# A change to a kernel

A Trainium2 kernel in Tile for eight cores. Each change is traced through the code before it is run; then its result is given, and at the end why.

## The inputs

From the reference program:

~~~python
kernel_name = 'mk_conv_seq_d2_conv_nchw512_r4_beae93'
~~~

The reference program's inputs, by name, type and shape, before any split over the cores:

~~~text
x: bfloat16 [16, 128, 32, 32]
L0_conv_norm_w: bfloat16 [128]
L0_conv_norm_b: bfloat16 [128]
L0_conv_qkv_w: bfloat16 [384, 128]
L0_conv_qkv_b: bfloat16 [384]
L0_conv_proj_w: bfloat16 [128, 128]
L0_conv_proj_b: bfloat16 [128]
L1_conv_norm1_w: bfloat16 [1, 128, 1, 1]
L1_conv_conv_w: bfloat16 [128, 128]
L1_conv_conv_b: bfloat16 [128]
L1_conv_norm2_w: bfloat16 [1, 128, 1, 1]
L1_conv_ffn_w1: bfloat16 [512, 128]
L1_conv_ffn_b1: bfloat16 [512]
L1_conv_ffn_w2: bfloat16 [128, 512]
L1_conv_ffn_b2: bfloat16 [128]
~~~

## The kernel

This version passes the check below.

~~~python
import concourse.bass as bass
import concourse.tile as tile
from concourse import mybir
from concourse.libnrt import (
    PhysicalAddress,
    get_dma_mask_from_physical,
    logical_to_physical_core_id,
)
F32 = mybir.dt.float32
BF16 = mybir.dt.bfloat16
I32 = mybir.dt.int32
ACTF = mybir.ActivationFunctionType
ALU = mybir.AluOpType
ET = mybir.EngineType
C = 128
L = 1024
NIMG = 2
BLOCKS = [(0, 0, 512), (0, 512, 512), (1, 0, 256), (1, 512, 512), (1, 256, 256)]
NB = len(BLOCKS)
NMID = 3
MCOLS = [sum(w for _, _, w in BLOCKS[:b]) for b in range(NMID + 1)]
PIECES = [[(c, 256) for c in range(0, w, 256)] for _, _, w in BLOCKS]
LAG = 2
UG = 3
TAIL = (
    "3A 0E 4U 4V 4N 0e 4O 4n 3B 3b 4L 1E 0F 0S 3C 4l 1e 0G 0T 4R 2E 1F 3D 1S 4r 4A 1G 3E 4B 1T 4b 2F 2S 3e 4C 3F 4D 3S 3G 3T 4E 4F 4S"
)
WARM = (8, 1, 2)
MID_WARM = (3, 4)
WARM_COLS = {False: 768, True: 256}
SAFE = 82944.0
def input_shard_spec():
    return {"x": (("core_a", "core_b", "hbm"), None, None, None)}
def kernel(tc, ins, outs):
    nc = tc.nc
    ins = {k: v[tuple(slice(None) for _ in v.shape)] for k, v in ins.items()}
    out = outs[0][:, :, :, :]
    out_v = out.rearrange("(r i) c h w -> i c r (h w)", i=NIMG)
    x_v = ins["x"].rearrange("i c h w -> i c (h w)")
    from contextlib import ExitStack
    with ExitStack() as es:
        cst = es.enter_context(tc.tile_pool(name="cst", bufs=1))
        stg = es.enter_context(tc.tile_pool(name="stg", bufs=1))
        ppool = es.enter_context(tc.tile_pool(name="pp", bufs=6))
        wk = es.enter_context(tc.tile_pool(name="wk", bufs=2))
        wl = es.enter_context(tc.tile_pool(name="wl", bufs=1))
        fb = es.enter_context(tc.tile_pool(name="fb", bufs=2))
        ps_m = es.enter_context(
            tc.tile_pool(name="ps_m", bufs=2, space=bass.MemoryType.PSUM)
        )
        s_scope = es.enter_context(ExitStack())
        ps_s = [
            s_scope.enter_context(
                tc.tile_pool(name=f"ps_s{a}", bufs=1, space=bass.MemoryType.PSUM)
            )
            for a in range(2)
        ]
        tail = {}
        turn = {"s": 0, "e": 0}
        def in_turn(kind, pools):
            turn[kind] += 1
            return pools[(turn[kind] - 1) % len(pools)]
        def misc(shape=(C, 512), dt=F32):
            if tail:
                tail["n"] += 1
                if tail["n"] % 3 == 0:
                    return tail["t"].tile(list(shape), dt, name="misc", tag="t")
            return ps_m.tile(list(shape), dt, name="misc", tag="m")
        def stile():
            return in_turn("s", ps_s).tile([C, UG * 512], F32, name="sps", tag="s")
        parts = [(b, k) for b in range(NB) for k in range(len(PIECES[b]))]
        sem_of = {p: a for a, p in enumerate(parts)}
        recv = {(b, k): stg.tile([C, 8, PIECES[b][k][1]], BF16, name=f"recv{b}{k}") for b, k in parts}
        ysb = {(b, k): stg.tile([C, PIECES[b][k][1]], BF16, name=f"ysb{b}{k}") for b, k in parts}
        cc = es.enter_context(
            tc.collective(
                replica_groups=[list(range(8))],
                shared_outs=[r[:] for r in recv.values()],
                sems=len(parts),
            )
        )
        ms = tc.manual_schedule(engines={ET.PE, ET.Activation, ET.DVE, ET.Pool})
        es.enter_context(ms)
        xs = [cst.tile([C, L], BF16, name=f"x{i}") for i in range(NIMG)]
        nc.sync.dma_start(out=xs[0][:, 0:512], in_=x_v[0, :, 0:512])
        nc.scalar.dma_start(out=xs[0][:, 512:1024], in_=x_v[0, :, 512:1024])
        qw_nat = cst.tile([C, 3, C], BF16, name="qw_nat")
        nc.sync.dma_start(
            out=qw_nat[:], in_=ins["L0_conv_qkv_w"].rearrange("(t p) c -> p t c", p=C)
        )
        NV = 11
        vecs = cst.tile([NV, C], BF16, name="vecs")
        vec_srcs = [
            ins["L0_conv_norm_w"],
            ins["L0_conv_norm_b"],
            ins["L0_conv_proj_b"],
            ins["L1_conv_conv_b"],
            ins["L1_conv_ffn_b2"],
            ins["L1_conv_norm1_w"].rearrange("a c h w -> (a c h w)"),
            ins["L1_conv_norm2_w"].rearrange("a c h w -> (a c h w)"),
        ]
        qb_row = cst.tile([1, 3 * C], BF16, name="qb_row")
        nc.scalar.dma_start(out=vecs[0:1, :], in_=vec_srcs[0][None, :])
        nc.sync.dma_start(out=vecs[1:2, :], in_=vec_srcs[1][None, :])
        nc.scalar.dma_start(out=qb_row[:], in_=ins["L0_conv_qkv_b"][None, :])
        nc.scalar.preload_act_table_set("exp_and_others")
        nc.sync.dma_start(out=xs[1][:], in_=x_v[1])
        for i in range(2, 7):
            nc.sync.dma_start(out=vecs[i : i + 1, :], in_=vec_srcs[i][None, :])
        nc.sync.dma_start(
            out=vecs[7:11, :], in_=ins["L1_conv_ffn_b1"].rearrange("(t c) -> t c", c=C)
        )
        pw_nat = cst.tile([C, C], BF16, name="pw_nat")
        nc.sync.dma_start(out=pw_nat[:], in_=ins["L0_conv_proj_w"])
        cw_nat = cst.tile([C, C], BF16, name="cw_nat")
        nc.sync.dma_start(out=cw_nat[:], in_=ins["L1_conv_conv_w"])
        w1_nat = cst.tile([C, 4, C], BF16, name="w1_nat")
        nc.sync.dma_start(
            out=w1_nat[:], in_=ins["L1_conv_ffn_w1"].rearrange("(t p) c -> p t c", p=C)
        )
        w2_nat = cst.tile([C, 4 * C], BF16, name="w2_nat")
        nc.sync.dma_start(out=w2_nat[:], in_=ins["L1_conv_ffn_w2"])
        ident = cst.tile([C, C], BF16, name="ident")
        identf = cst.tile([C, C], F32, name="identf")
        nc.gpsimd.memset(identf[:], 0.0)
        nc.gpsimd.affine_select(
            out=identf[:], in_=identf[:], compare_op=ALU.not_equal, fill=1.0, base=0,
            pattern=[[-1, C]], channel_multiplier=1,
        )
        neg_half = cst.tile([C, 8], F32, name="neg_half")
        nc.gpsimd.memset(neg_half[:], -0.5)
        vT = [[cst.tile([C, 4, 8, 32], BF16, name=f"vT{i}{h}") for h in range(2)] for i in range(NIMG)]
        pw_pad = cst.tile([C, 8, 32], BF16, name="pw_pad")
        mneg = cst.tile([C, 4, 4, 32], BF16, name="mneg")
        for h in range(2):
            nc.gpsimd.memset(vT[0][h][:, :, :, 16:32], 1.0)
        nc.gpsimd.memset(mneg[:], 0.0)
        nc.gpsimd.memset(pw_pad[:], 0.0)
        ones_b = cst.tile([C, C], BF16, name="ones_b")
        nc.vector.memset(ones_b[:], 1.0)
        junk = cst.tile([C, 512], BF16, name="junk")
        nc.vector.memset(junk[:], 0.0)
        mean_col = cst.tile([C, 1], BF16, name="mean_col")
        nc.vector.memset(mean_col[:], 1.0 / C)
        wqT = cst.tile([C, 8, 32], BF16, name="wqT")
        wkT = cst.tile([C, 8, 32], BF16, name="wkT")
        wvT = cst.tile([C, 8, 16], BF16, name="wvT")
        nc.vector.memset(wqT[:], 0.0)
        nc.vector.memset(wkT[:], 0.0)
        brow = cst.tile([1, 3, 8, 32], BF16, name="brow")
        nc.vector.memset(brow[:], 0.0)
        nc.vector.memset(brow[:, 1, :, 16:17], 1.0)
        nc.vector.tensor_copy(ident[:], identf[:])
        gsum = cst.tile([C, 32], F32, name="gsum")
        nc.vector.tensor_reduce(
            out=gsum[:], in_=identf[:].rearrange("p (g k) -> p g k", k=4),
            axis=mybir.AxisListType.X, op=ALU.add,
        )
        gmat = cst.tile([C, 32, 4], F32, name="gmat")
        nc.vector.tensor_scalar(
            out=gmat[:], in0=gsum[:, :, None].to_broadcast([C, 32, 4]),
            scalar1=0.25, scalar2=None, op0=ALU.mult,
        )
        hid = [[cst.tile([C, 512], BF16, name=f"hid{i}{h}") for h in range(2)] for i in range(NIMG)]
        qT = [
            [[cst.tile([C, 512], BF16, name=f"q{i}{g}{h}") for h in range(2)] for g in range(2)]
            for i in range(NIMG)
        ]
        kT = [
            [[cst.tile([C, 512], BF16, name=f"k{i}{g}{h}") for h in range(2)] for g in range(2)]
            for i in range(NIMG)
        ]
        vcol = cst.tile([C, NV], F32, name="vcol")
        bcol = cst.tile([C, 6], F32, name="bcol")
        bvb = cst.tile([C, 2], BF16, name="bvb")
        pbias = cst.tile([C, 1], F32, name="pbias")
        pwT = cst.tile([C, 2, C], BF16, name="pwT")
        cwT = cst.tile([C, C], BF16, name="cwT")
        w1T = cst.tile([C, 4 * C], BF16, name="w1T")
        w2T = cst.tile([C, 4, C], BF16, name="w2T")
        dsel = cst.tile([C, 4], BF16, name="dsel")
        hsel = cst.tile([C, 4], BF16, name="hsel")
        hselh = cst.tile([C, 4], F32, name="hselh")
        NW, NBB, PB, CB, B2, N1W, N2W, B1 = range(8)
        gnt = {}
        def gn_stats(i, h):
            if h == 0:
                gnt[i] = cst.tile([C, 2, 6], F32, name=f"bnst{i}")
            nc.vector.bn_stats(
                out=gnt[i][:, h, :], in_=xs[i][:, 512 * h : 512 * h + 512]
            )
        def gn_mm(i):
            st = gnt[i]
            mv = wk.tile([C, 2], F32, name="mv", tag="mv")
            nc.vector.bn_aggr(out=mv[:], in_=st[:].rearrange("p a b -> p (a b)"))
            nc.vector.scalar_tensor_tensor(
                out=mv[:, 1:2], in0=mv[:, 0:1], scalar=mv[:, 0:1], in1=mv[:, 1:2],
                op0=ALU.mult, op1=ALU.add,
            )
            gnt[i] = mv
        def gn_mm2(i):
            st2 = gnt[i]
            gps = misc((C, 2))
            nc.tensor.matmul(
                gps[:], lhsT=gmat[:].rearrange("p g k -> p (g k)"), rhs=st2[:],
                start=True, stop=True,
            )
            gm = wk.tile([C, 5], F32, name="gm", tag="gm")
            nc.vector.tensor_copy(gm[:, 0:1], gps[:, 0:1])
            nc.vector.tensor_scalar(
                out=gm[:, 2:3], in0=gps[:, 0:1], scalar1=-1.0, scalar2=None, op0=ALU.mult
            )
            nc.vector.tensor_scalar(
                out=gm[:, 1:2], in0=gps[:, 1:2], scalar1=1e-5, scalar2=None, op0=ALU.add
            )
            nc.vector.scalar_tensor_tensor(
                out=gm[:, 3:4], in0=gm[:, 0:1], scalar=gm[:, 2:3], in1=gm[:, 1:2],
                op0=ALU.mult, op1=ALU.add,
            )
            rs = wk.tile([C, 3], F32, name="rs", tag="rs")
            nc.gpsimd.tensor_tensor(
                out=rs[:, 0:1], in0=gm[:, 3:4], in1=neg_half[:, 0:1], op=ALU.pow
            )
            gnt[i] = (gm, rs)
        def gn_mw(i):
            gm, rs = gnt[i]
            nc.vector.tensor_tensor(
                out=gm[:, 4:5], in0=gm[:, 0:1], in1=vcol[:, NW : NW + 1], op=ALU.mult
            )
        def gn_scale(i):
            gm, rs = gnt[i]
            nc.vector.tensor_tensor(
                out=rs[:, 1:2], in0=rs[:, 0:1], in1=vcol[:, NW : NW + 1], op=ALU.mult
            )
            nc.vector.scalar_tensor_tensor(
                out=rs[:, 2:3], in0=rs[:, 0:1], scalar=gm[:, 4:5],
                in1=vcol[:, NBB : NBB + 1], op0=ALU.mult, op1=ALU.subtract,
            )
            for h in range(2):
                nc.vector.tensor_scalar(
                    out=hid[i][h][:],
                    in0=xs[i][:, 512 * h : 512 * h + 512],
                    scalar1=rs[:, 1:2], scalar2=rs[:, 2:3],
                    op0=ALU.mult, op1=ALU.subtract,
                )
                if (i, h) == (0, 0):
                    nc.vector.tensor_copy(bcol[:], sa[:, 128:134])
        def qk_mm(dst_ps, i, s, g, h):
            w = (wqT, wkT)[s]
            nc.tensor.matmul(
                dst_ps,
                lhsT=w[:, 4 * g : 4 * g + 4, :].rearrange("c h k -> c (h k)"),
                rhs=hid[i][h][:], start=True, stop=True,
            )
        def qk_evac(src_ps, i, s, g, h, act=False, cols=slice(0, 512)):
            dst = (qT, kT)[s][i][g][h][:, cols]
            src_ps = src_ps[:, cols]
            bias = bcol[:, 2 * s + g : 2 * s + g + 1]
            if act:
                nc.scalar.activation(out=dst, in_=src_ps, func=ACTF.Identity, bias=bias)
            else:
                nc.vector.tensor_scalar(
                    out=dst, in0=src_ps, scalar1=bias, scalar2=None, op0=ALU.add,
                )
        def warm_up(sp, cols):
            nc.tensor.matmul(
                sp[:, 0:cols], lhsT=ones_b[:], rhs=junk[:, 0:cols],
                start=True, stop=True,
            )
        wt = stile()
        for r in range(WARM[0]):
            warm_up(wt, 512)
        gn_stats(0, 0)
        gn_stats(0, 1)
        gn_mm(0)
        gn_mm2(0)
        warm_up(wt, 512)
        st = stile()
        tp = st[:, 0:192].bitcast(BF16)
        sa = st[:, 512:1024]
        vps = st[:, 1024:1040].bitcast(BF16)
        nc.tensor.transpose(vps[:, 0:2], vecs[0:2, :], ident[0:2, 0:2])
        for t in range(3):
            nc.tensor.transpose(tp[:, C * t : C * t + C], qw_nat[:, t, :], ident[:])
        tpv = tp.rearrange("c (h k) -> c h k", k=48)
        nc.vector.tensor_copy(vcol[:, 0:2], vps[:, 0:2])
        nc.vector.tensor_copy(wqT[:, :, 0:16], tpv[:, :, 0:16])
        gn_mw(0)
        nc.vector.tensor_copy(wkT[:, :, 0:16], tpv[:, :, 16:32])
        qbv = qb_row[:].rearrange("p (h s k) -> p s h k", s=3, k=16)
        nc.scalar.activation(out=brow[:, :, :, 0:16], in_=qbv, func=ACTF.Copy)
        for s in range(3):
            for g in range(2):
                nc.tensor.matmul(
                    sa[:, 128 + 2 * s + g : 128 + 2 * s + g + 1],
                    lhsT=brow[:, s, 4 * g : 4 * g + 4, :].rearrange("p h k -> p (h k)"),
                    rhs=ones_b[0:1, 0:1],
                    start=True, stop=True,
                )
        for r in range(WARM[1]):
            warm_up(wt, 512)
        gn_scale(0)
        sb = misc()
        sc = misc()
        for c, dst in ((0, sb[:, 0:256]), (256, st[:, 1280:1536])):
            nc.tensor.matmul(
                dst, lhsT=wqT[:, 0:4, :].rearrange("c h k -> c (h k)"),
                rhs=hid[0][0][:, c : c + 256], start=True, stop=True,
            )
        qk_mm(sc[:], 0, 1, 0, 0)
        for r in range(WARM[2]):
            warm_up(wt, 512)
        qk_evac(st[:, 1024:1536], 0, 0, 0, 0, act=True, cols=slice(256, 512))
        qk_evac(sb, 0, 0, 0, 0, cols=slice(0, 256))
        qk_evac(sc, 0, 1, 0, 0, act=True, cols=slice(0, 128))
        nc.vector.tensor_copy(wvT[:], tpv[:, :, 32:48])
        nc.vector.tensor_reduce(
            out=hselh[:], in_=identf[:].rearrange("p (j k) -> p j k", k=32),
            axis=mybir.AxisListType.X, op=ALU.add,
        )
        nc.vector.tensor_copy(hsel[:], hselh[:])
        nc.vector.tensor_copy(
            dsel[:], identf[:].rearrange("p (j k) -> p j k", k=32)[:, :, 16]
        )
        qk_evac(sc, 0, 1, 0, 0, cols=slice(128, 512))
        def f_qk(i, s, g, h):
            ps = misc()
            qk_mm(ps[:], i, s, g, h)
            qk_evac(ps, i, s, g, h)
        def f_v(i, half):
            ps = misc()
            for t in range(4):
                nc.tensor.matmul(
                    ps[:, 128 * t : 128 * t + 128],
                    lhsT=hid[i][half][:, 128 * t : 128 * t + 128],
                    rhs=wvT[:].rearrange("c h k -> c (h k)"),
                    start=True, stop=True,
                )
            nc.vector.tensor_copy(
                vT[i][half][:, :, :, 0:16],
                ps[:].rearrange("p (s h k) -> p s h k", s=4, h=8),
            )
        flag = [cst.tile([1, 1], I32, name=f"flag{i}") for i in range(3)]
        sqt = {}
        def f_square(i, s, g, h):
            src = (qT, kT)[s][i][g][h]
            t = wk.tile([C, 512], BF16, name="sq", tag=f"sq{s}{g}{h}", bufs=1)
            nc.vector.tensor_tensor(out=t[:], in0=src[:], in1=src[:], op=ALU.mult)
            sqt[(i, s, g, h)] = t
        kmax = [cst.tile([1, 1], F32, name=f"kmax{i}") for i in range(NIMG)]
        def f_norm(i, halves, keys):
            q = [(i, 0, g, h) for g in range(2) for h in halves]
            k = [(i, 1, g, h) for g in range(2) for h in range(2)] if keys else []
            mc = wk.tile([C, 2], BF16, name="mc", tag="mc")
            for tiles in [q + k] if len(q + k) < 7 else [q, k]:
                ps = misc((C, 16 * len(tiles)))
                for a, tl in enumerate(tiles):
                    for t in range(4):
                        nc.tensor.matmul(
                            ps[:, 16 * a + 4 * t : 16 * a + 4 * t + 4],
                            lhsT=sqt[tl][:, 128 * t : 128 * t + 128],
                            rhs=hsel[:], start=True, stop=True,
                        )
                for c, part in enumerate((q, k)):
                    if part and part[0] in tiles:
                        a = 16 * tiles.index(part[0])
                        nc.vector.tensor_reduce(
                            out=mc[:, c : c + 1], in_=ps[:, a : a + 16 * len(part)],
                            axis=mybir.AxisListType.X, op=ALU.max,
                        )
                if tiles is not k and len(q + k) > 6:
                    yield 1
            yield mc
        def f_flag2(fl, i, mc, keys):
            n = 1 + keys
            ps = misc((1, n, C))
            for s in range(n):
                nc.tensor.matmul(
                    ps[:, s, :], lhsT=mc[:, s : s + 1], rhs=ident[:],
                    start=True, stop=True,
                )
            m2 = wk.tile([1, 2], F32, name="m2", tag="m2")
            nc.vector.tensor_reduce(
                out=m2[:, 0:n], in_=ps[:], axis=mybir.AxisListType.X, op=ALU.max,
            )
            if keys:
                nc.vector.tensor_copy(kmax[i][:], m2[:, 1:2])
            nc.vector.tensor_scalar(
                out=fl[:], in0=m2[:, 0:1], scalar1=kmax[i][:], scalar2=SAFE,
                op0=ALU.mult, op1=ALU.is_le,
            )
        def gen_pro0():
            f_v(0, 0)
            yield 0
            f_qk(0, 1, 0, 1)
            yield 1
            f_qk(0, 0, 1, 0)
            f_square(0, 0, 0, 0)
            f_square(0, 1, 0, 0)
            yield 1
            f_qk(0, 1, 1, 0)
            f_square(0, 1, 0, 1)
            f_square(0, 0, 1, 0)
            yield 1
            f_qk(0, 1, 1, 1)
            f_square(0, 1, 1, 0)
            yield 1
            f_v(0, 1)
            f_square(0, 1, 1, 1)
            yield 1
            (mc,) = f_norm(0, [0], True)
            yield 1
            f_flag2(flag[0], 0, mc, True)
            yield 1
            f_qk(0, 0, 0, 1)
            yield 1
            f_qk(0, 0, 1, 1)
            f_square(0, 0, 0, 1)
            yield 1
            f_square(0, 0, 1, 1)
            yield 2
            (mc,) = f_norm(0, [1], False)
            yield 1
            f_flag2(flag[2], 0, mc, False)
        def gen_w():
            vp = misc((C, 16), BF16)
            nc.tensor.transpose(vp[:, 0:NV], vecs[0:NV, :], ident[0:NV, 0:NV])
            nc.vector.tensor_copy(vcol[:, 2:NV], vp[:, 2:NV])
            nc.vector.tensor_copy(
                pw_pad[:, :, 0:16], pw_nat[:].rearrange("o (h k) -> o h k", k=16)
            )
            yield 1
            pp = misc((C, 2, C), BF16)
            for g in range(2):
                nc.tensor.transpose(
                    pp[:, g, :],
                    pw_pad[:, 4 * g : 4 * g + 4, :].rearrange("o h k -> o (h k)"),
                    ident[:],
                )
            nc.vector.tensor_copy(pwT[:], pp[:])
            nc.vector.tensor_copy(bvb[:], bcol[:, 4:6])
            yield 2
            pb = misc((C, 1))
            for g in range(2):
                nc.tensor.matmul(
                    pb[:], lhsT=pwT[:, g, :], rhs=bvb[:, g : g + 1],
                    start=(g == 0), stop=(g == 1),
                )
            nc.vector.tensor_tensor(
                out=pbias[:], in0=pb[:], in1=vcol[:, PB : PB + 1], op=ALU.add
            )
            yield 1
            cp = misc((C, C), BF16)
            nc.tensor.transpose(cp[:], cw_nat[:], ident[:])
            nc.vector.tensor_copy(cwT[:], cp[:])
            yield 1
            wp = misc((C, 4, C), BF16)
            for t in range(4):
                nc.tensor.transpose(wp[:, t, :], w1_nat[:, t, :], ident[:])
            nc.vector.tensor_scalar(
                out=w1T[:], in0=wp[:].rearrange("c t h -> c (t h)"),
                scalar1=vcol[:, N2W : N2W + 1], scalar2=None, op0=ALU.mult,
            )
            yield 1
            wp2 = misc((C, 4, C), BF16)
            for t in range(4):
                nc.tensor.transpose(wp2[:, t, :], w2_nat[:, C * t : C * t + C], ident[:])
            nc.vector.tensor_copy(w2T[:], wp2[:])
        def gen_img1():
            for h in range(2):
                nc.gpsimd.memset(vT[1][h][:, :, :, 16:32], 1.0)
            gn_stats(1, 0)
            gn_stats(1, 1)
            yield 1
            gn_mm(1)
            yield 1
            gn_mm2(1)
            yield 2
            gn_mw(1)
            gn_scale(1)
            yield 2
            for g in range(2):
                for s in range(2):
                    for h in range(2):
                        f_qk(1, s, g, h)
                        yield 1
                        f_square(1, s, g, h)
                f_v(1, g)
                yield 1
            yield 1
            for mc in f_norm(1, [0, 1], True):
                yield 1
            f_flag2(flag[1], 1, mc, True)
        def put_max(i, parts, sp):
            for g, hf in parts:
                mxs = fb.tile([C, 4, 4, 2], F32, name="mxs", tag="mxs")
                for j in range(4):
                    rows = slice(32 * j, 32 * j + 32)
                    for tt in range(4):
                        for h in range(2):
                            nc.tensor.matmul(
                                sp[:], lhsT=qT[i][g][hf][rows, 128 * tt : 128 * tt + 128],
                                rhs=kT[i][g][h][rows, :], start=True, stop=True,
                            )
                            nc.vector.tensor_reduce(
                                out=mxs[:, tt, j, h : h + 1], in_=sp[:],
                                axis=mybir.AxisListType.X, op=ALU.max,
                            )
                nc.vector.tensor_reduce(
                    out=mneg[:, :, :, 16], in_=mxs[:], axis=mybir.AxisListType.X,
                    op=ALU.max,
                )
                nc.vector.tensor_scalar(
                    out=mneg[:, :, :, 16], in0=mneg[:, :, :, 16], scalar1=-1.0,
                    scalar2=None, op0=ALU.mult,
                )
                for tt in range(4):
                    nc.tensor.matmul(
                        sp[:, 128 * tt : 128 * tt + 128],
                        lhsT=mneg[:, tt].rearrange("p h k -> p (h k)"),
                        rhs=ident[:], start=True, stop=True,
                    )
                qs = qT[i][g][hf][:]
                nc.vector.tensor_tensor(out=qs, in0=sp[:], in1=qs, op=ALU.add)
        def unless_safe(fl, engines):
            safe = nc.values_load(
                fl[:], engines=engines, min_val=0, max_val=1,
                skip_runtime_bounds_check_because="result of a comparison",
            )
            return tc.If(safe == 0, preferred_fallthrough_block=False)
        an_t = {}
        def gen_norm(b, g, pv):
            w = BLOCKS[b][2]
            nt = w // C
            pvs = wk.tile([C, 512], BF16, name="pvs", tag="pvs")
            nc.vector.tensor_copy(pvs[:, 0:w], pv[:, 0:w])
            yield -1
            dps = misc((C, 4, 4))
            for t in range(nt):
                nc.tensor.matmul(
                    dps[:, t, :], lhsT=pvs[:, C * t : C * t + C], rhs=dsel[:],
                    start=True, stop=True,
                )
            rt = wk.tile([C, 4, 4], F32, name="rt", tag="rt")
            nc.vector.reciprocal(rt[:, 0:nt], dps[:, 0:nt])
            rx = wk.tile([C, 4, 4, 32], BF16, name="rx", tag="rx")
            nc.gpsimd.tensor_copy(
                rx[:, 0:nt], rt[:, 0:nt, :, None].to_broadcast([C, nt, 4, 32])
            )
            yield 1
            rb = misc()
            for t in range(nt):
                nc.tensor.matmul(
                    rb[:, C * t : C * t + C],
                    lhsT=rx[:, t].rearrange("p j k -> p (j k)"),
                    rhs=ident[:], start=True, stop=True,
                )
            an = wk.tile([C, 512], BF16, name=f"an{g}", tag=f"an{g}", bufs=4)
            nc.vector.tensor_tensor(
                out=an[:, 0:w], in0=pvs[:, 0:w], in1=rb[:, 0:w], op=ALU.mult
            )
            an_t[(b, g)] = an
            if g == 1:
                yield 1
        def rms(b, src, nm, wcol=None):
            w = BLOCKS[b][2]
            nt = w // C
            sq = wk.tile([C, 512], BF16, name="rsq", tag="rsq")
            yield "cut"
            nc.vector.tensor_tensor(out=sq[:, 0:w], in0=src[:], in1=src[:], op=ALU.mult)
            yield -2
            mp = misc((C, 4))
            for t in range(nt):
                nc.tensor.matmul(
                    mp[:, t : t + 1], lhsT=sq[:, C * t : C * t + C], rhs=mean_col[:],
                    start=True, stop=True,
                )
            me = wk.tile([C, 4], F32, name="me", tag="me")
            nc.vector.tensor_scalar(
                out=me[:, 0:nt], in0=mp[:, 0:nt], scalar1=1e-8, scalar2=None, op0=ALU.add
            )
            rr = wk.tile([C, 4], BF16, name="rr", tag="rr")
            nc.gpsimd.tensor_tensor(
                out=rr[:, 0:nt], in0=me[:, 0:nt], in1=neg_half[:, 0:nt], op=ALU.pow
            )
            yield 1
            rb = misc()
            for t in range(nt):
                nc.tensor.matmul(
                    rb[:, C * t : C * t + C],
                    lhsT=rr[:, t : t + 1].to_broadcast([C, C]),
                    rhs=ident[:], start=True, stop=True,
                )
            if nm == "a" and b < NMID:
                xn = mid_x[:, MCOLS[b] : MCOLS[b] + w]
            else:
                xn = wl.tile([C, w], BF16, name=f"xn{nm}{b}")
            if wcol is None:
                nc.vector.tensor_tensor(out=xn[:], in0=src[:], in1=rb[:, 0:w], op=ALU.mult)
            else:
                nc.vector.scalar_tensor_tensor(
                    out=xn[:], in0=src[:], scalar=wcol, in1=rb[:, 0:w],
                    op0=ALU.mult, op1=ALU.mult,
                )
            rms_out[(b, nm)] = xn
        rms_out = {}
        mid_x = wl.tile([C, MCOLS[NMID]], BF16, name="mid_x")
        mid_h = wl.tile([C, MCOLS[NMID]], BF16, name="mid_h")
        def gen_l1(b):
            i, t0, w = BLOCKS[b]
            pp = misc()
            for g in range(2):
                nc.tensor.matmul(
                    pp[:, 0:w], lhsT=pwT[:, g, :], rhs=an_t[(b, g)][:, 0:w],
                    start=(g == 0), stop=(g == 1),
                )
            x1 = wl.tile([C, w], F32, name=f"x1{b}")
            nc.vector.scalar_tensor_tensor(
                out=x1[:], in0=pp[:, 0:w], scalar=pbias[:], in1=xs[i][:, t0 : t0 + w],
                op0=ALU.add, op1=ALU.add,
            )
            yield from rms(b, x1, "a", vcol[:, N1W : N1W + 1])
            yield "gate"
            if b < NMID:
                h1 = mid_h[:, MCOLS[b] : MCOLS[b] + w]
                if b == 0:
                    nc.scalar.activation(out=mid_h[:], in_=mid_x[:], func=ACTF.Gelu)
            else:
                h1 = wl.tile([C, w], BF16, name=f"h1{b}")
                nc.scalar.activation(
                    out=h1[:], in_=rms_out[(b, "a")][:], func=ACTF.Gelu
                )
            yield 1
            cp = misc()
            if b < 2:
                for _ in range(MID_WARM[b]):
                    warm_up(cp, 512)
            nc.tensor.matmul(cp[:, 0:w], lhsT=cwT[:], rhs=h1[:], start=True, stop=True)
            x2 = wl.tile([C, w], F32, name=f"x2{b}")
            nc.vector.scalar_tensor_tensor(
                out=x2[:], in0=cp[:, 0:w], scalar=vcol[:, CB : CB + 1], in1=x1[:],
                op0=ALU.add, op1=ALU.add,
            )
            yield from rms(b, x2, "b")
            yield "gate"
            xn2 = rms_out[(b, "b")]
            h2 = wl.tile([C, 4, w], BF16, name=f"h2{b}")
            per = 1024 // w
            for t0_ in range(0, 4, per):
                fp = in_turn("e", tail["e"]).tile([C, 1024], F32, name="fp", tag="e")
                for t in range(per):
                    nc.tensor.matmul(
                        fp[:, w * t : w * t + w],
                        lhsT=w1T[:, C * (t0_ + t) : C * (t0_ + t) + C],
                        rhs=xn2[:], start=True, stop=True,
                    )
                for t in range(per):
                    nc.scalar.activation(
                        out=h2[:, t0_ + t, :], in_=fp[:, w * t : w * t + w],
                        func=ACTF.Gelu, bias=vcol[:, B1 + t0_ + t : B1 + t0_ + t + 1],
                    )
                if t0_ + per < 4:
                    yield "cut"
            yield 2
            for k, (c0, cw) in enumerate(PIECES[b]):
                yp = misc()
                for t in range(4):
                    nc.tensor.matmul(
                        yp[:, 0:cw], lhsT=w2T[:, t, :], rhs=h2[:, t, c0 : c0 + cw],
                        start=(t == 0), stop=(t == 3),
                    )
                nc.vector.scalar_tensor_tensor(
                    out=ysb[b, k][:], in0=yp[:, 0:cw], scalar=vcol[:, B2 : B2 + 1],
                    in1=x2[:, c0 : c0 + cw], op0=ALU.add, op1=ALU.add,
                )
                yield 0
                send(b, k)
                if k + 1 < len(PIECES[b]):
                    yield 0
        def send(b, k):
            i, t0, _ = BLOCKS[b]
            c0, cw = PIECES[b][k]
            cols = slice(t0 + c0, t0 + c0 + cw)
            mine, got, sem = ysb[b, k], recv[b, k], cc.sems[sem_of[b, k]]
            for arm in tc.SwitchCoreId([ET.Pool, ET.SP]):
                rank = arm.logical % 8
                base = arm.logical - rank
                phys = [
                    logical_to_physical_core_id(base + r, arm.node_id_4)
                    for r in range(8)
                ]
                me = arm.pa.phys
                if rank == 0:
                    cc.wait_entry_barrier(synchronizes=[got[:]])
                    nc.sync.dma_start(out=out_v[i, :, 0, cols], in_=mine[:])
                    total = sum(
                        get_dma_mask_from_physical(phys[r], me).bit_count()
                        for r in range(1, 8)
                    )
                    cc.wait_inc(sem, total, acquire=[got[:]])
                    nc.sync.dma_start(out=out_v[i, :, 1:8, cols], in_=got[:, 1:8, :])
                else:
                    pa = PhysicalAddress.from_phys(phys[0], node_id=arm.node_id_4)
                    cc.remote_dma(
                        got[:, rank, :], mine[:],
                        remote_sem=sem, pid=pa.pnc, routing_id=pa.rid,
                        dma_engine_mask=get_dma_mask_from_physical(me, phys[0]),
                    )
        units = [
            (b, g, sg, j)
            for b in range(NB) for g in range(2)
            for sg in range(8 * BLOCKS[b][2] // 512) for j in range(4)
        ]
        cuts = list(range(0, 32, UG)) + list(range(32, len(units) + UG, UG))
        groups = [units[a:z] for a, z in zip(cuts[:-1], cuts[1:])]
        NS = len(groups)
        ptiles = {}
        pvt = {}
        last_step = {}
        for n, grp in enumerate(groups):
            for u in grp:
                last_step[u[0]] = n
        def s_unit(dst, unit):
            b, g, sg, j = unit
            i, t0, w = BLOCKS[b]
            for k in range(512 // w):
                st = sg * (512 // w) + k
                nc.tensor.matmul(
                    dst[:, w * k : w * k + w],
                    lhsT=kT[i][g][st // 4][
                        32 * j : 32 * j + 32, 128 * (st % 4) : 128 * (st % 4) + 128
                    ],
                    rhs=qT[i][g][t0 // 512][32 * j : 32 * j + 32, t0 % 512 : t0 % 512 + w],
                    start=True, stop=True,
                )
        def exp_act(dst, src):
            nc.scalar.activation(out=dst, in_=src, func=ACTF.Exp, scale=0.25)
        def emit_s(n, warm=0):
            sp = stile()
            for c in range(0, warm, 512):
                warm_up(sp[:, c:], min(512, warm - c))
            for u, unit in enumerate(groups[n]):
                s_unit(sp[:, 512 * u : 512 * u + 512], unit)
            pt = ppool.tile([C, UG * 512], BF16, name="pt", tag="pt")
            w = 512 * len(groups[n])
            exp_act(pt[:, 0:w], sp[:, 0:w])
            return pt
        def redo_s(n, pt, sp):
            for u, unit in enumerate(groups[n]):
                s_unit(sp, unit)
                exp_act(pt[:, 512 * u : 512 * u + 512], sp[:])
        def emit_pv(n, pt):
            for u, (b, g, sg, j) in enumerate(groups[n]):
                i, t0, w = BLOCKS[b]
                if (b, g) not in pvt:
                    pvt[(b, g)] = misc()
                pv = pvt[(b, g)]
                for k in range(512 // w):
                    st = sg * (512 // w) + k
                    nc.tensor.matmul(
                        pv[32 * j : 32 * j + 32, 0:w],
                        lhsT=vT[i][st // 4][:, st % 4, 4 * g + j, :],
                        rhs=pt[:, 512 * u + w * k : 512 * u + w * k + w],
                        start=(st == 0), stop=(st == 7),
                        skip_group_check=True,
                    )
                    if (st, j) == (7, 3):
                        post.append((b, g, pv))
        post = []
        fill = {}
        gated = {}
        def add(name, gen, n, prio):
            fill[name] = [gen, n, prio, False]
        def run(name, n):
            f = fill[name]
            r = next(f[0], "end")
            if r == "cut" and not tail:
                r = next(f[0], "end")
            if r == "end":
                del fill[name]
            elif r == "gate":
                gated[name] = fill.pop(name)
            else:
                f[1] = n + (0 if r == "cut" else abs(r))
                f[3] = r != "cut" and r < 0
            return r
        def open_gate(name, n):
            f = gated.pop(name)
            f[1] = n
            f[2] = name - 9
            fill[name] = f
        def chain(b, g, pv):
            yield from gen_norm(b, g, pv)
            if g == 1:
                yield from gen_l1(b)
        def do_post(n):
            while post:
                b, g, pv = post.pop(0)
                name = b if g == 1 else (b, 0)
                add(name, chain(b, g, pv), n, -1 if b < NMID else 8)
                run(name, n)
                if g == 1:
                    fill[name][2] = 5 + b if b < 2 else -2
        def fillers(n, k):
            big, none = False, True
            for _ in range(k):
                ready = [(f[2], f[1], nm) for nm, f in fill.items() if f[1] <= n]
                if not ready:
                    break
                nm = min(ready, key=lambda r: r[0:2])[2]
                big = big or nm in ("pro0", "i1") or isinstance(nm, int)
                run(nm, n)
                none = False
            return none, big
        def light(n):
            ready = [(f[2], f[1], nm) for nm, f in fill.items() if f[1] <= n and f[3]]
            if ready and not opens(n) and n not in IFS:
                return min(ready, key=lambda r: r[0:2])[2]
        def opens(n):
            return any(u[0:2] not in pvt for u in groups[n - LAG])
        IF0 = 8
        IFS = (IF0, 16, 42, 47)
        QUIET = (IF0, 15, 16, 41, 46, 47)
        G1 = 42
        MID = 67
        add("pro0", gen_pro0(), 0, -2)
        heavy = False
        idle = True
        for n in range(NS):
            lt = light(n) if n > IF0 and idle else None
            heavy = max(heavy, lt is not None)
            ptiles[n] = emit_s(
                n, warm=0 if n in (0, G1 + 1, G1 + 6) else WARM_COLS[heavy]
            )
            heavy = False
            if lt is not None:
                run(lt, n)
            if n >= LAG:
                emit_pv(n - LAG, ptiles.pop(n - LAG))
            if n == IF0:
                with unless_safe(flag[0], [ET.PE, ET.DVE, ET.Activation]):
                    sp = misc()
                    put_max(0, [(0, 0), (1, 0)], sp)
                    for r in range(n + 1):
                        if r in ptiles:
                            redo_s(r, ptiles[r], sp)
                        else:
                            pt = fb.tile([C, UG * 512], BF16, name="rpt", tag="rpt")
                            redo_s(r, pt, sp)
                            emit_pv(r, pt)
            if n == 16:
                with unless_safe(flag[2], [ET.PE, ET.DVE]):
                    put_max(0, [(0, 1), (1, 1)], misc())
            if n == G1:
                assert "i1" not in fill, "i1"
                with unless_safe(flag[1], [ET.PE, ET.DVE]):
                    put_max(1, [(0, 0), (0, 1)], misc())
            if n == G1 + 5:
                with unless_safe(flag[1], [ET.PE, ET.DVE]):
                    put_max(1, [(1, 0), (1, 1)], misc())
            idle, nb = True, len(post)
            do_post(n)
            if not nb and n not in QUIET and (n < G1 or n + 1 == NS or not opens(n + 1)):
                idle, heavy = fillers(n, 2 if n in (0, NS - 1) else 1)
            if n == 9:
                add("w", gen_w(), n, 0)
            if n == 10:
                add("i1", gen_img1(), n, -0.5)
            if n == MID:
                assert sorted(gated) == list(range(NMID)), (gated, fill)
                for nm in range(NMID):
                    open_gate(nm, n)
                    run(nm, n)
                    fill[nm][1] = NS
            if n == MID + 2:
                for nm in (0, 1):
                    run(nm, n)
                    fill[nm][1] = n + 1 + 2 * nm
                fill[2][1] = n + 1
        s_scope.close()
        tail["e"] = [
            es.enter_context(
                tc.tile_pool(name=f"ps_e{a}", bufs=1, space=bass.MemoryType.PSUM)
            )
            for a in range(2)
        ]
        tail["t"] = es.enter_context(
            tc.tile_pool(name="ps_t", bufs=1, space=bass.MemoryType.PSUM)
        )
        tail["n"] = 0
        wt = tail["t"].tile([C, 512], F32, name="wt", tag="w")
        assert not fill, fill
        for tok in TAIL.split():
            if tok[0] == "W":
                for _ in range(int(tok[1:])):
                    warm_up(wt, 512)
                continue
            b = int(tok[0])
            if tok[1] in "UV":
                n = NS - 2 if tok[1] == "U" else NS - 1
                emit_pv(n, ptiles.pop(n))
                continue
            if tok[1] == "N":
                do_post(NS)
                continue
            if b in gated:
                open_gate(b, NS)
            run(b, NS)
        assert not fill and not gated, (list(fill), list(gated))
~~~

## The check

Each version is built for the chip and then run in the instruction-level simulator with its race detector on. The run must end, and the outputs must be finite and agree with the reference within bounds. A version can fail by a data race, a semaphore race, a deadlock, NaN or inf, wrong values, a read of memory that it has not written, or a refusal by the build. The simulator fills memory that was never written with NaN and refuses most reads of bytes that still belong to an earlier tile. Tile gives a tile its slot at its first write; tiles of one tag take their slots in the order in which the code first writes them, while other ready work may be reordered; a deadlock over slots is found when the kernel is built.

## Change 1, to the kernel above

~~~diff
--- before.py
+++ after.py
@@ -774,8 +774,10 @@
         def run(name, n):
             f = fill[name]
             r = next(f[0], "end")
+            print('LOG', n, name, r)
             if r == "cut" and not tail:
                 r = next(f[0], "end")
+            print('LOG', n, name, r)
             if r == "end":
                 del fill[name]
             elif r == "gate":
@@ -818,7 +820,7 @@
                 return min(ready, key=lambda r: r[0:2])[2]
         def opens(n):
             return any(u[0:2] not in pvt for u in groups[n - LAG])
-        IF0 = 8
+        IF0 = 9
         IFS = (IF0, 16, 42, 47)
         QUIET = (IF0, 15, 16, 41, 46, 47)
         G1 = 42
@@ -861,7 +863,7 @@
             idle, nb = True, len(post)
             do_post(n)
             if not nb and n not in QUIET and (n < G1 or n + 1 == NS or not opens(n + 1)):
-                idle, heavy = fillers(n, 2 if n in (0, NS - 1) else 1)
+                idle, heavy = fillers(n, 2 if n == NS - 1 else 1)
             if n == 9:
                 add("w", gen_w(), n, 0)
             if n == 10:
~~~

### Trace

1. Hunks in order.
   - `run` gains two `print('LOG', ...)` lines, which act only in Python while building.
   - `IF0` goes from 8 to 9, moving the first conditional, one member each of `IFS` and `QUIET`, and the `n > IF0` test.
   - `fillers` at n=0 gets 1 trip instead of 2. This shifts when later generators take `misc` (tag "m", 2 PSUM slots) and the `wk` tags.

2. Prints. They format n, name and r, all defined at that point. No instruction is added. Closed.

3. Does pro0 still write before its readers? New runs: n=0 `f_v(0,0)`; 1 k g0 h1; 2 q g1 h0; 3 k g1 h0; 4 k g1 h1; 5 `f_v(0,1)`; 6 norm; 7 flag[0]; 8 q g0 h1.
   - Unit 16, the first to use `kT[0][0][1]`, is in group 5.
   - Its PV at n=7 reads `vT[0][1]`, written at n=5.
   - The conditional at 9 reads flag[0], written at 7.

   Closed by those orders.

4. The conditional at n=9. `ptiles` holds groups 8 and 9, and groups 0 to 7 are redone through `rpt` and `emit_pv`. Group 9 ends at unit 29, so unit 31 is not reached and no spurious post occurs. `pv` takes one "m" slot and `sp` the other. Closed.

5. Second half of pro0. n=9 is quiet; n=10 q g1 h1; n=11 squares, `yield 2` gives 13; n=12 has a post; n=13 norm; n=14 flag[2]. The conditional at 16 finds it written. In the old schedule n=11 was free and ran the first step of i1, so one filler slot is lost.

6. Does i1 end before 42? New: A at 17, B 19, C 20 (next at 22), w1 at 21, D 22. n=23 has a post. q1 to q4 run at 24 to 27, v0 28, four more 29 to 32, v1 33. 34 has a post; the empty step is at 35, (1,0) ends at 36, and norms and flag are at 37, 38, 39. The assert holds. In the old schedule w had run twice by 22; now it has run once.

7. Filler w, new: w2 at 40 (`yield 2`, next 42), w3 42, w4 43, w5 45, w6 48. Old: w3 40, w4 42, w5 43, w6 45, and n=48 went to chain 0. Chain 0 has priority 5 and w has 0, so chain 0's third run leaves n=48. n=49 has no filler, because group 48 holds unit 144 and `opens(50)` is true. n=50 has a post. Chain 0's third run is therefore the filler at n=51.

8. Does the assert at `MID` hold? Chain 0: third run 51, then 53, 56, gate at 59. Chain 2: 55, 56, 57, 58, 60, gate at 61. Chain 1: 62, 63, 65 (light), gate at 67 in `fillers`, which precedes the assert. It holds.

9. Does a delayed chain hold a slot too long? `pvs = wk.tile([C, 512], BF16, name="pvs", tag="pvs")` comes from `wk`, `bufs=2`. It is written in run 1 and last read in run 3: `in0=pvs[:, 0:w], in1=rb[:, 0:w]`. By hand:
   - (0,0): written 12, last read 18.
   - Chain 0: written 23, last read 51.
   - (1,0): written 34, last read 36.
   - Chain 1: written 44 (unit 127 is in group 42), last read 62.
   - (2,0): written 50 (unit 143 is in group 48).

   At n=50 both slots are live, held by chains 0 and 1. The DVE copy `nc.vector.tensor_copy(pvs[:, 0:w], pv[:, 0:w])` for (2,0) needs one released. The earlier release is the DVE multiply of chain 0 at n=51, which stands behind that copy.

10. Can the scheduler move that multiply ahead? `tc.manual_schedule(engines={ET.PE, ET.Activation, ET.DVE, ET.Pool})` names DVE, so the written order holds on that engine. Tiles of the tag are also first written in code order. The copy waits for a release that follows it on its own queue, which is a cycle. In the old schedule chain 0's multiply was at n=48, before the copy at n=50, so two slots sufficed.

11. `rx` and `rt` have the same shape. Chain 0's `rx` is written at 24 and read at 51 by PE. Chain 1's is written at 48 and read at 62. (2,0) writes a third in the light run at 51, ahead of chain 0's filler. That is a second shortage, met just after the first.

12. Ranking. The `pvs` shortage at n=50 is certain on every schedule and is seen when slots are assigned at build. No assert or unwritten read comes earlier. The forecast is a deadlock over the two `pvs` slots, reported by the build.

Verdict before the run: it deadlocks (chance of passing: 4 in 100).

### Result

The version deadlocked.

~~~text
concourse.bass_interp.DeadlockException: Deadlock detected!
Tile pvs_1861 (needed by I-1862, InstTensorCopy from kernel.py::536) is waiting for a slot of tag 'pvs' (without tag= or offset=, a tile's tag is its name) of pool 'wk' (bufs=2); all of that tag's slots are held by pvs_1079, pvs_1586.
If the tiles on a line above must be live at the same time, raise bufs= for their tag or give some of them another tag.
Core 0, ins I-1874, InstMatmult from kernel.py::540 deadlocked waiting for instruction I-1862, InstTensorCopy from kernel.py::536 to complete in instruction I-1874
Core 0, ins I-1875, InstMatmult from kernel.py::540 deadlocked waiting for instruction I-1862, InstTensorCopy from kernel.py::536 to complete in instruction I-1875
Core 0, ins I-1875, InstMatmult from kernel.py::540 deadlocked waiting for instruction I-1874, InstMatmult from kernel.py::540 to start in instruction I-1875
Core 0, ins I-1877, InstReciprocal from kernel.py::545 deadlocked waiting for instruction I-1874, InstMatmult from kernel.py::540 to complete in instruction I-1877
Core 0, ins I-1877, InstReciprocal from kernel.py::545 deadlocked waiting for instruction I-1875, InstMatmult from kernel.py::540 to complete in instruction I-1877
Core 0, ins I-1877, InstReciprocal from kernel.py::545 deadlocked waiting for instruction I-1862, InstTensorCopy from kernel.py::536 to start in instruction I-1877
Core 0, ins I-1879, InstTensorCopy from kernel.py::547 deadlocked waiting for instruction I-1877, InstReciprocal from kernel.py::545 to complete in instruction I-1879
Core 0, ins I-1880, InstMatmult from kernel.py::760 deadlocked waiting for instruction I-1875, InstMatmult from kernel.py::540 to start in instruction I-1880
Core 0, ins I-1881, InstMatmult from kernel.py::760 deadlocked waiting for instruction I-1880, InstMatmult from kernel.py::760 to start in instruction I-1881
Core 0, ins I-1882, InstMatmult from kernel.py::760 deadlocked waiting for instruction I-
~~~

## Trying a fix

Steps 9 and 10 found this fault: I-1862, the `tensor_copy` into `pvs_1861`, needs a third slot of tag 'pvs' (bufs=2), while `pvs_1079` and `pvs_1586` are chains 0 and 1. A repair can supply three slots; step 11's `rx` shortage needs the same.

~~~diff
--- before.py
+++ after.py
@@ -533,5 +533,5 @@
             w = BLOCKS[b][2]
             nt = w // C
-            pvs = wk.tile([C, 512], BF16, name="pvs", tag="pvs")
+            pvs = wk.tile([C, 512], BF16, name="pvs", tag="pvs", bufs=3)
             nc.vector.tensor_copy(pvs[:, 0:w], pv[:, 0:w])
             yield -1
@@ -544,5 +544,5 @@
             rt = wk.tile([C, 4, 4], F32, name="rt", tag="rt")
             nc.vector.reciprocal(rt[:, 0:nt], dps[:, 0:nt])
-            rx = wk.tile([C, 4, 4, 32], BF16, name="rx", tag="rx")
+            rx = wk.tile([C, 4, 4, 32], BF16, name="rx", tag="rx", bufs=3)
             nc.gpsimd.tensor_copy(
                 rx[:, 0:nt], rt[:, 0:nt, :, None].to_broadcast([C, nt, 4, 32])
~~~

Live `pvs` and `rx` tiles peak at three: chains 0 and 1 and (2,0). Chain 0 lets go at n=51, (2,0) at 52, before chain 2 writes at 55 and 56, so three suffice. `rt`, `rsq`, `rr` and `an` stay within their counts. The extra slots add 2 KiB per partition to roughly 175 KiB, under about 208 KiB. From `MID` on the order matches the passing kernel. A miscounted PSUM slot of tag "m" is the remaining risk, a small one. Chance of passing: 88 in 100.

The patched version passed the check.

The run confirms three `pvs` slots, with both lines of the change kept; the patched version was not run on a chip. The patch cures the fault and costs 2 KiB per partition. "step 11's `rx` shortage needs the same" is false by the code: two `rx` slots bring a wait that ends, so that hunk is not needed. Letting chain 0's third run go before the last run of `gen_w`, so that its multiply is at n=48 again, is another place to mend, which no run tested; the earlier runs of `gen_w` write `pwT` and `pbias`, which chain 0's fourth run reads.

## Why change 1 failed

The rule comes from the code: `manual_schedule` includes `ET.DVE`, so a DVE write that waits for a slot deadlocks when the read that frees the slot stands behind it on DVE. Before the change two `pvs` slots sufficed, because chain 0's multiply at n=48 preceded the copy of (2,0) at n=50. By the code, the hunk that takes one filler run away at n=0 costs the slot: the last run of `gen_w` falls on n=48 and the multiply on n=51. The move of `IF0` alone would leave both where they were. With three slots that copy waits for no later read.

On a chip. The build stops while the instructions are being ordered, so no program exists and nothing reaches a chip.

The trace in hindsight. The forecast before the run of change 1 was right, and by the real cause. Steps 7, 9 and 10 decided it, and they hold: the slot count, the run times and the DVE order recount as written.

Step 11 is partly false: "a second shortage, met just after the first". For `rx` there is a wait but no second deadlock. The `rx` copy of (2,0) is a Pool write. It can wait for chain 0's PE matmuls at n=51, which do not stand behind it and do not need it; PE first needs that `rx` at n=52. Its `rt` is also wrongly counted in, since chain 0's Pool copy reads it at n=24. The patched version has three `rx` slots, so its run does not test this; the code settles it.

To carry over. When a change moves filler steps in a manually ordered kernel, recount for each rotating tag how many tiles are live at each first write. Call a shortage a deadlock only if the releasing read stands behind the waiting write, on its queue or through a dependency.
